# A change to a kernel

A Trainium2 kernel in raw Bass. Each change is traced through the code before it is run; then its result is given, and at the end why.

## The inputs

From the reference program:

~~~python
kernel_name = 'mk_conv_preact_d1_conv_nhwc128_34a615'
_drawn_inputs = setup_inputs
def setup_inputs(seed: int = 0):
    np.random.seed(seed)
    _w = jnp.asarray
    def _rec_inputs():
        import jax
        import jax.numpy as jnp
        _gk = jax.random.key(seed)
        x = -1.904e-05 + 0.9999 * jax.random.normal(jax.random.fold_in(_gk, 1), (8, 200, 288, 128), jnp.float32)
        return x
    x = _rec_inputs()
    def _L0_conv_setup():
        import jax, jax.numpy as jnp
        import numpy as np
        B, N, L, D, K = (8, 200, 288, 128, 128)
        key = jax.random.key(seed)
        ks = jax.random.split(key, 6)
        s = 1.0 / np.sqrt(D)
        return {'X': jax.random.normal(ks[0], (B, N, L, D), dtype=jnp.float32), 'pattern': jax.random.normal(ks[1], (K, D), dtype=jnp.float32), 'Wq': jax.random.normal(ks[2], (D, D), dtype=jnp.float32) * s, 'bq': jax.random.normal(ks[3], (D,), dtype=jnp.float32) * s, 'Wk': jax.random.normal(ks[4], (D, D), dtype=jnp.float32) * s, 'bk': jax.random.normal(ks[5], (D,), dtype=jnp.float32) * s}
    _L0_conv_all = _L0_conv_setup()
    _L0_conv_in = {k: v for k, v in _L0_conv_all.items() if k in ('pattern', 'Wq', 'bq', 'Wk', 'bk', )}
    del _L0_conv_all
    return {
        "x": x,
        "L0_conv_pattern": _L0_conv_in["pattern"],
        "L0_conv_Wq": _L0_conv_in["Wq"],
        "L0_conv_bq": _L0_conv_in["bq"],
        "L0_conv_Wk": _L0_conv_in["Wk"],
        "L0_conv_bk": _L0_conv_in["bk"],
    }
def setup_inputs(seed=0):
    import zlib
    import numpy as np
    out = dict(_drawn_inputs(seed))
    spreads = {}
    factors = {'L0_conv_bq': 4.64, 'L0_conv_bk': 8.0}
    for name, (base, spread) in spreads.items():
        noise = np.random.default_rng([zlib.crc32(name.encode()), seed]).standard_normal(out[name].shape)
        drawn = base * np.exp(spread * noise) if base else spread * noise
        out[name] = jnp.asarray(drawn.astype(out[name].dtype))
    for name, factor in factors.items():
        out[name] = (out[name] * factor).astype(out[name].dtype)
    return out
~~~

## The kernel

This version passes the check below.

~~~python
from contextlib import ExitStack
import concourse.bass as bass
from concourse import mybir
ALU = mybir.AluOpType
ACT = mybir.ActivationFunctionType
F32 = mybir.dt.float32
AX_X = mybir.AxisListType.X
P = 128
TILES = 3
GROUP_CHUNK = 3
CHUNK_T = TILES * GROUP_CHUNK
SLAB_CHUNKS = 5
SLABS = 10
SLAB_BUFS = 6
PAIRS = SLABS // 2
HELD_FROM = 7
CHUNKS = SLABS * SLAB_CHUNKS
HELD = (SLABS - HELD_FROM) * SLAB_CHUNKS
AGAIN = CHUNKS - HELD
XBUFS = 5
STEPS = CHUNKS * GROUP_CHUNK
NG = 32
EPS = 1e-5
RING = 3
BANKS = 2
LOWEST = -3.0e38
TURN_LAG = 3
MIX_LAG = 4
RECIP_LAG = 3
STATS_STEPS = 134
SUM_AT, MEAN_AT, SQUARES_AT, MOMENTS_AT, SCALE_AT = 137, 139, 142, 144, 147
POOL_VARIANCES_AT, POOL_SQUARES_AT, POOL_RSTD_AT = 133, 136, 141
NORM_PE, NORM_DVE, NORM_POOL = 3, 9, 4
def program(nc, x, pattern, Wq, bq, Wk, bk, out):
    B, H, W_, C = x.shape
    K = pattern.shape[0]
    assert C == P and K == P
    tokens = H * W_
    assert tokens == P * CHUNKS * CHUNK_T
    assert AGAIN % XBUFS == 0 and SLABS + SLAB_BUFS >= HELD_FROM + SLABS - HELD_FROM
    CW = C // NG
    W1 = C + 1
    inv_sqrt_d = float(C) ** -0.5
    half_count = 2 * SLAB_CHUNKS * CHUNK_T * CW // 2
    means = PAIRS * 2
    G = B * STEPS
    SPARE = TILES * K
    x_chunks = x.rearrange("b h w c -> (b h w c)").rearrange("(n p f) -> n p f", p=P, f=CHUNK_T * C)
    out_chunks = out.rearrange("b h w c -> (b h w c)").rearrange("(n p f) -> n p f", p=P, f=CHUNK_T * C)
    with ExitStack() as ctx:
        def sb(name, shape, dt=F32):
            return ctx.enter_context(nc.sbuf_tensor(name, shape, dt))
        def sem(name):
            return ctx.enter_context(nc.semaphore(name))
        slab = sb("slab", [P, SLAB_BUFS, SLAB_CHUNKS, CHUNK_T * C])
        x_sb = sb("x_sb", [P, XBUFS, CHUNK_T * C])
        xT_sb = sb("xT_sb", [P, RING, TILES * P])
        shift_sb = sb("shift_sb", [P, RING, TILES * K])
        top = sb("top", [P, RING, TILES])
        prob_sb = sb("prob_sb", [P, RING, TILES * P])
        y_sb = sb("y_sb", [P, RING, TILES * C])
        rsum = sb("rsum", [P, RING, TILES])
        ident = sb("ident", [P, P])
        mean_w = sb("mean_w", [P, P])
        pat_aug = sb("pat_aug", [P, W1])
        Wq_sb = sb("Wq_sb", [P, C])
        Wk_sb = sb("Wk_sb", [P, C])
        bq_sb = sb("bq_sb", [P, 1])
        bk_sb = sb("bk_sb", [P, 1])
        WkT_sb = sb("WkT_sb", [P, P])
        patT_sb = sb("patT_sb", [P, P])
        patkT_sb = sb("patkT_sb", [P, K])
        A_sb = sb("A_sb", [P, K])
        bias_c = sb("bias_c", [P, K])
        M_sb = sb("M_sb", [P, 2, K])
        bias_sb = sb("bias_sb", [P, K])
        stats = sb("stats", [P, NG, PAIRS, 6])
        mean_sum = sb("mean_sum", [P, NG])
        dev = sb("dev", [P, NG, means])
        dev2 = sb("dev2", [P, NG, means])
        spread = sb("spread", [P, NG, means])
        spread_sum = sb("spread_sum", [P, NG])
        by_channel = sb("by_channel", [P, 2, NG, CW])
        neg_mean = sb("neg_mean", [P, 1])
        var_eps = sb("var_eps", [P, 1])
        minus_half = sb("minus_half", [P, 1])
        part_weight = sb("part_weight", [P, NG])
        rstd = sb("rstd", [P, 1])
        def banks(name):
            return ctx.enter_context(nc.psum_tensor(name, [P, BANKS, 512], F32))
        xT_ps = banks("xT_ps")
        logit_ps = banks("logit_ps")
        turn_ps = banks("turn_ps")
        mix_ps = banks("mix_ps")
        x_turned = sem("x_turned")
        x_cols = sem("x_cols")
        logits_ready = sem("logits_ready")
        maxed = sem("maxed")
        shifted = sem("shifted")
        logits_turned = sem("logits_turned")
        probs = sem("probs")
        mixed = sem("mixed")
        recips = sem("recips")
        scaled = sem("scaled")
        added = sem("added")
        x_loaded = [sem(f"x_loaded{i}") for i in range(XBUFS)]
        out_stored = [sem(f"out_stored{i}") for i in range(2)]
        slab_loaded = [sem(f"slab_loaded{i}") for i in range(SLAB_BUFS)]
        pair_used = sem("pair_used")
        consts_loaded = sem("consts_loaded")
        pool_const = sem("pool_const")
        vec_const = sem("vec_const")
        set_pe = sem("set_pe")
        set_dve = sem("set_dve")
        norm_pe = sem("norm_pe")
        norm_dve = sem("norm_dve")
        norm_pool = sem("norm_pool")
        block = ctx.enter_context(nc.Block())
        def wait_group(eng, done, g):
            if g >= 0:
                eng.wait_ge(done, g + 1)
        def input_chunk(a):
            return AGAIN + a if a < HELD else a - HELD
        def chunk_place(b, a):
            if a < HELD:
                return slab[:, (SLABS * b + HELD_FROM + a // SLAB_CHUNKS) % SLAB_BUFS, a % SLAB_CHUNKS, :]
            return x_sb[:, (a - HELD) % XBUFS, :]
        def group_columns(g):
            b, k = divmod(g, STEPS)
            cols = slice(k % GROUP_CHUNK * TILES * C, (k % GROUP_CHUNK + 1) * TILES * C)
            return chunk_place(b, k // GROUP_CHUNK)[:, cols]
        def tile(ap, buf, t, width=P, step=P):
            return ap[:, buf, t * step:t * step + width]
        @block.sync
        def _(sp):
            def load_piece(b, j, i):
                buf = (SLABS * b + j) % SLAB_BUFS
                sp.dma_start(slab[:, buf, i, :],
                             x_chunks[b * CHUNKS + j * SLAB_CHUNKS + i]).then_inc(slab_loaded[buf], 16)
            def wait_pair(b, p):
                sp.wait_ge(pair_used, b * PAIRS + p + 1)
            def load_again(b, i):
                sp.dma_start(x_sb[:, i % XBUFS, :], x_chunks[b * CHUNKS + i]).then_inc(x_loaded[i % XBUFS], 16)
            def wait_stored(w):
                sp.wait_ge(out_stored[w % 2], (w // 2 + 1) * 16)
            for j in range(SLABS):
                if j >= SLAB_BUFS and j % 2 == 0:
                    wait_pair(0, (j - SLAB_BUFS) // 2)
                for i in range(SLAB_CHUNKS):
                    load_piece(0, j, i)
            for i in range(XBUFS):
                load_again(0, i)
            for j in range(3):
                if j != 1:
                    wait_pair(0, (j + SLABS - SLAB_BUFS) // 2)
                for i in range(SLAB_CHUNKS):
                    load_piece(1, j, i)
            def refill(w):
                b, a = divmod(w, CHUNKS)
                if a < HELD:
                    if b + 1 < B:
                        load_piece(b + 1, 3 + a // SLAB_CHUNKS, a % SLAB_CHUNKS)
                else:
                    nxt = a - HELD + XBUFS
                    if nxt < AGAIN:
                        load_again(b, nxt)
                    elif b + 1 < B:
                        load_again(b + 1, nxt - AGAIN)
            def load_ahead(b, a):
                at = a - 2 * SLAB_CHUNKS
                if at < 0 or at >= 7 * SLAB_CHUNKS:
                    return
                j, i = 6 + at // SLAB_CHUNKS, at % SLAB_CHUNKS
                to = b + 1 + j // SLABS
                if to >= B:
                    return
                if i == 0:
                    wait_pair(b + 1, (j - SLAB_BUFS) // 2)
                load_piece(to, j % SLABS, i)
            for w in range(B * CHUNKS):
                b, a = divmod(w, CHUNKS)
                wait_group(sp, added, w * GROUP_CHUNK + GROUP_CHUNK - 1)
                sp.dma_start(out_chunks[b * CHUNKS + input_chunk(a)],
                             chunk_place(b, a)).then_inc(out_stored[w % 2], 16)
                wait_stored(w)
                refill(w)
                load_ahead(b, a)
        @block.gpsimd
        def _(pool):
            pool.memset(part_weight[:, :], 1.0 / half_count).then_inc(pool_const, 1)
            pool.memset(ident[:, :], 0.0).then_inc(pool_const, 1)
            pool.memset(mean_w[:, :], 1.0 / (P * means)).then_inc(pool_const, 1)
            pool.memset(minus_half[:, :], -0.5).then_inc(pool_const, 1)
            pool.wait_ge(pool_const, 4)
            pool.affine_select(out=ident[:, :], in_=ident[:, :], compare_op=ALU.not_equal, fill=1.0,
                               base=0, pattern=[[-1, P]], channel_multiplier=1).then_inc(pool_const, 1)
            def own_variances(b):
                pool.wait_ge(norm_dve, b * NORM_DVE + 1)
                own = stats[:, :, :, :].rearrange("p g s (h f) -> p g (s h) f", f=3)[:, :, :, 2]
                weight = part_weight[:, :].unsqueeze(2).broadcast_to((P, NG, means))
                pool.tensor_tensor(spread[:, :, :], own, weight, ALU.mult).then_inc(norm_pool, 1)
            def squares(b):
                pool.wait_ge(norm_dve, b * NORM_DVE + 3)
                pool.tensor_tensor(dev2[:, :, :], dev[:, :, :], dev[:, :, :], ALU.mult).then_inc(norm_pool, 1)
                pool.wait_ge(norm_pool, b * NORM_POOL + 2)
                pool.tensor_tensor(spread[:, :, :], spread[:, :, :], dev2[:, :, :], ALU.add).then_inc(norm_pool, 1)
            def inverse_std(b):
                pool.wait_ge(norm_dve, b * NORM_DVE + 7)
                pool.tensor_tensor(rstd[:, :], var_eps[:, :], minus_half[:, :], ALU.pow).then_inc(norm_pool, 1)
            own_variances(0)
            squares(0)
            inverse_std(0)
            for g in range(G):
                b, k = divmod(g, STEPS)
                if b + 1 < B:
                    if k == POOL_VARIANCES_AT:
                        own_variances(b + 1)
                    if k == POOL_SQUARES_AT:
                        squares(b + 1)
                    if k == POOL_RSTD_AT:
                        inverse_std(b + 1)
                wait_group(pool, scaled, g)
                pool.tensor_tensor(group_columns(g), group_columns(g), y_sb[:, g % RING, :],
                                   ALU.add).then_inc(added, 1)
        @block.scalar
        def _(act):
            for dst, src in ((Wk_sb[:, :], Wk), (pat_aug[:, 0:C], pattern), (Wq_sb[:, :], Wq),
                             (bq_sb[:, :], bq.rearrange("(p a) -> p a", a=1)),
                             (bk_sb[:, :], bk.rearrange("(p a) -> p a", a=1))):
                act.dma_start(dst, src).then_inc(consts_loaded, 16)
            def evacuate_x(g):
                wait_group(act, logits_ready, g - RING)
                act.wait_ge(x_turned, g + 1)
                act.activation(xT_sb[:, g % RING, :], xT_ps[:, g % BANKS, 0:TILES * P],
                               ACT.Copy).then_inc(x_cols, 1)
            def scale(g):
                wait_group(act, added, g - RING)
                act.wait_ge(recips, g + 1)
                for t in range(TILES):
                    last = act.activation(tile(y_sb, g % RING, t), tile(mix_ps, g % BANKS, t, C, W1),
                                          ACT.Copy, scale=rsum[:, g % RING, t:t + 1])
                last.then_inc(scaled, 1)
            def exponential(g):
                wait_group(act, mixed, g - RING)
                act.wait_ge(logits_turned, g + 1)
                act.activation(prob_sb[:, g % RING, :], turn_ps[:, g % BANKS, 0:TILES * P],
                               ACT.Exp).then_inc(probs, 1)
            for s in range(G + MIX_LAG + 1):
                if s < G:
                    evacuate_x(s)
                if 0 <= s - MIX_LAG - 1 < G:
                    scale(s - MIX_LAG - 1)
                if 0 <= s - TURN_LAG < G:
                    exponential(s - TURN_LAG)
        @block.vector
        def _(dve):
            dve.memset(pat_aug[:, C:W1], 1.0).then_inc(vec_const, 1)
            dve.wait_ge(set_pe, 1)
            dve.tensor_copy(WkT_sb[:, :], xT_ps[:, 0, 0:P]).then_inc(set_dve, 1)
            dve.tensor_copy(patT_sb[:, :], xT_ps[:, 0, P:2 * P]).then_inc(set_dve, 1)
            dve.wait_ge(set_pe, 2)
            dve.tensor_scalar(patkT_sb[:, :], logit_ps[:, 0, 0:K], bk_sb[:, 0:1], None, ALU.add).then_inc(set_dve, 1)
            dve.wait_ge(set_pe, 3)
            dve.tensor_scalar(A_sb[:, :], turn_ps[:, 0, 0:K], inv_sqrt_d, None, ALU.mult).then_inc(set_dve, 1)
            dve.tensor_scalar(bias_c[:, :], turn_ps[:, 0, K:2 * K], inv_sqrt_d, None, ALU.mult).then_inc(set_dve, 1)
            def pair_stats(b, p, group):
                first = (SLABS * b + 2 * p) % SLAB_BUFS
                if group == 0:
                    for j in (2 * p, 2 * p + 1):
                        turn = (SLABS * b + j) // SLAB_BUFS + 1
                        dve.wait_ge(slab_loaded[(SLABS * b + j) % SLAB_BUFS], 16 * SLAB_CHUNKS * turn)
                view = slab[:, first:first + 2].rearrange("p s i (t g e) -> p (s i t) g e", g=NG, e=CW)
                done = dve.bn_stats(stats[:, group, p, :], view[:, :, group, :])
                if group == NG - 1:
                    done.then_inc(pair_used, 1)
            part = stats[:, :, :, :].rearrange("p g s (h f) -> p g (s h) f", f=3)
            def link(b, step, ins):
                ins.then_inc(norm_dve, 1)
                dve.wait_ge(norm_dve, b * NORM_DVE + step)
            def by_channels(b, step, i, s):
                link(b, step, dve.tensor_copy(by_channel[:, i], s[:, :].unsqueeze(2).broadcast_to((P, NG, CW))))
            def sum_of_means(b):
                dve.wait_ge(pair_used, (b + 1) * PAIRS)
                link(b, 1, dve.tensor_reduce(mean_sum[:, :], part[:, :, :, 1], AX_X, ALU.add))
                by_channels(b, 2, 0, mean_sum)
            def deviations(b):
                dve.wait_ge(norm_pe, b * NORM_PE + 1)
                mean = logit_ps[:, MEAN_AT % BANKS, SPARE:SPARE + NG].unsqueeze(2).broadcast_to((P, NG, means))
                link(b, 3, dve.tensor_tensor(dev[:, :, :], part[:, :, :, 1], mean, ALU.subtract))
            def sum_of_squares(b):
                dve.wait_ge(norm_pool, b * NORM_POOL + 3)
                link(b, 4, dve.tensor_reduce(spread_sum[:, :], spread[:, :, :], AX_X, ALU.add))
                by_channels(b, 5, 1, spread_sum)
            def moments(b):
                dve.wait_ge(norm_pe, b * NORM_PE + 2)
                got = logit_ps[:, MOMENTS_AT % BANKS, SPARE:SPARE + 2]
                link(b, 6, dve.tensor_scalar(neg_mean[:, :], got[:, 0:1], -1.0, None, ALU.mult))
                link(b, 7, dve.tensor_scalar(var_eps[:, :], got[:, 1:2], EPS, None, ALU.add))
            def scale_rows(b):
                dve.wait_ge(norm_pool, (b + 1) * NORM_POOL)
                link(b, 8, dve.tensor_scalar(M_sb[:, b % 2, :], A_sb[:, :], rstd[:, 0:1], None, ALU.mult))
            def bias(b):
                dve.wait_ge(norm_pe, b * NORM_PE + 3)
                link(b, 9, dve.tensor_tensor(bias_sb[:, :], logit_ps[:, 0, SPARE:SPARE + K], bias_c[:, :], ALU.add))
            def largest(g):
                for t in range(TILES):
                    own = tile(logit_ps, g % BANKS, t)
                    last = dve.tensor_tensor_reduce(own, own, bias_sb[:, :], 1.0, LOWEST, ALU.add, ALU.max,
                                                    top[:, g % RING, t:t + 1])
                last.then_inc(maxed, 1)
            def shift(g):
                wait_group(dve, logits_turned, g - RING)
                dve.wait_ge(maxed, g + 1)
                dve.tensor_tensor(shift_sb[:, g % RING, :].rearrange("p (t k) -> p t k", t=TILES),
                                  logit_ps[:, g % BANKS, 0:TILES * K].rearrange("p (t k) -> p t k", t=TILES),
                                  top[:, g % RING, :].unsqueeze(2).broadcast_to((P, TILES, K)),
                                  ALU.subtract).then_inc(shifted, 1)
            def reciprocal(g):
                wait_group(dve, scaled, g - RING)
                dve.wait_ge(mixed, g + 1)
                sums = mix_ps[:, g % BANKS, 0:TILES * W1].rearrange("p (t c) -> p t c", t=TILES)[:, :, C]
                dve.reciprocal(rsum[:, g % RING, :], sums).then_inc(recips, 1)
            def stats_due(b, k):
                if b + 1 >= B or k >= STATS_STEPS:
                    return []
                lo, hi = (PAIRS * NG * i // STATS_STEPS for i in (k, k + 1))
                return [divmod(i, NG) for i in range(lo, hi)]
            for p in range(PAIRS):
                for group in range(NG):
                    pair_stats(0, p, group)
            sum_of_means(0)
            deviations(0)
            sum_of_squares(0)
            moments(0)
            scale_rows(0)
            bias(0)
            for g in range(G):
                b, k = divmod(g, STEPS)
                due = stats_due(b, k)
                dve.wait_ge(logits_ready, g + 1)
                if k == 0 and b > 0:
                    bias(b)
                if k == MOMENTS_AT and b + 1 < B:
                    moments(b + 1)
                largest(g)
                for p, group in due[:1]:
                    pair_stats(b + 1, p, group)
                shift(g)
                if g >= RECIP_LAG:
                    reciprocal(g - RECIP_LAG)
                for p, group in due[1:]:
                    pair_stats(b + 1, p, group)
                if b + 1 < B:
                    if k == SUM_AT:
                        sum_of_means(b + 1)
                    if k == MEAN_AT:
                        deviations(b + 1)
                    if k == SQUARES_AT:
                        sum_of_squares(b + 1)
                    if k == SCALE_AT:
                        scale_rows(b + 1)
            for g in range(G - RECIP_LAG, G):
                reciprocal(g)
        @block.tensor
        def _(pe):
            pe.wait_ge(consts_loaded, 16 * 5)
            pe.wait_ge(pool_const, 5)
            pe.wait_ge(vec_const, 1)
            pe.transpose(xT_ps[:, 0, 0:P], Wk_sb[:, :], ident[:, :])
            pe.transpose(xT_ps[:, 0, P:2 * P], pat_aug[:, 0:C], ident[:, :]).then_inc(set_pe, 1)
            pe.wait_ge(set_dve, 2)
            pe.matmul(logit_ps[:, 0, 0:K], WkT_sb[:, :], patT_sb[:, :], start=True, stop=True).then_inc(set_pe, 1)
            pe.wait_ge(set_dve, 3)
            pe.matmul(turn_ps[:, 0, 0:K], Wq_sb[:, :], patkT_sb[:, :], start=True, stop=True)
            pe.matmul(turn_ps[:, 0, K:2 * K], bq_sb[:, :].broadcast_to((P, P)), patkT_sb[:, :],
                      start=True, stop=True).then_inc(set_pe, 1)
            pe.wait_ge(set_dve, 5)
            def mean_product(b):
                pe.wait_ge(norm_dve, b * NORM_DVE + 1)
                pe.matmul(logit_ps[:, MEAN_AT % BANKS, SPARE:SPARE + NG], mean_w[:, :], mean_sum[:, :],
                          start=True, stop=True).then_inc(norm_pe, 1)
            def moment_products(b):
                pe.wait_ge(norm_dve, b * NORM_DVE + 5)
                for i in range(2):
                    last = pe.matmul(logit_ps[:, MOMENTS_AT % BANKS, SPARE + i:SPARE + i + 1],
                                     by_channel[:, i].rearrange("p g e -> p (g e)"),
                                     mean_w[:, 0:1], start=True, stop=True)
                last.then_inc(norm_pe, 1)
            def bias_product(b):
                pe.wait_ge(norm_dve, b * NORM_DVE + 8)
                pe.matmul(logit_ps[:, 0, SPARE:SPARE + K], neg_mean[:, :].broadcast_to((P, P)),
                          M_sb[:, b % 2, :], start=True, stop=True).then_inc(norm_pe, 1)
            def turn_x(g):
                b, k = divmod(g, STEPS)
                a = k // GROUP_CHUNK
                if a >= HELD and k % GROUP_CHUNK == 0:
                    i = a - HELD
                    pe.wait_ge(x_loaded[i % XBUFS], (b * (AGAIN // XBUFS) + i // XBUFS + 1) * 16)
                wait_group(pe, x_cols, g - BANKS)
                x_now = group_columns(g)
                for t in range(TILES):
                    last = pe.transpose(tile(xT_ps, g % BANKS, t), x_now[:, t * C:(t + 1) * C], ident[:, :])
                last.then_inc(x_turned, 1)
            def logits(g):
                b, k = divmod(g, STEPS)
                wait_group(pe, shifted, g - BANKS)
                if b + 1 < B:
                    if k == MEAN_AT:
                        mean_product(b + 1)
                    if k == MEAN_AT + BANKS:
                        pe.wait_ge(norm_dve, (b + 1) * NORM_DVE + 3)
                    if k == MOMENTS_AT:
                        moment_products(b + 1)
                if k == 0 and b > 0:
                    bias_product(b)
                pe.wait_ge(x_cols, g + 1)
                for t in range(TILES):
                    last = pe.matmul(tile(logit_ps, g % BANKS, t), tile(xT_sb, g % RING, t), M_sb[:, b % 2, :],
                                     start=True, stop=True)
                last.then_inc(logits_ready, 1)
            def turn_logits(g):
                wait_group(pe, probs, g - BANKS)
                pe.wait_ge(shifted, g + 1)
                for t in range(TILES):
                    last = pe.transpose(tile(turn_ps, g % BANKS, t), tile(shift_sb, g % RING, t), ident[:, :])
                last.then_inc(logits_turned, 1)
            def mix(g):
                wait_group(pe, scaled, g - BANKS)
                pe.wait_ge(probs, g + 1)
                for t in range(TILES):
                    last = pe.matmul(tile(mix_ps, g % BANKS, t, W1, W1), tile(prob_sb, g % RING, t), pat_aug[:, :],
                                     start=True, stop=True)
                last.then_inc(mixed, 1)
            mean_product(0)
            moment_products(0)
            bias_product(0)
            pe.wait_ge(norm_dve, NORM_DVE)
            for s in range(G + MIX_LAG):
                if s < G:
                    turn_x(s)
                if 0 <= s - 1 < G:
                    logits(s - 1)
                if 0 <= s - TURN_LAG < G:
                    turn_logits(s - TURN_LAG)
                if 0 <= s - MIX_LAG < G:
                    mix(s - MIX_LAG)
_INS = ['x', 'L0_conv_pattern', 'L0_conv_Wq', 'L0_conv_bq', 'L0_conv_Wk', 'L0_conv_bk']
_OUTS = [((8, 200, 288, 128), 'float32')]
def kernel(**inputs):
    import numpy as _np
    import concourse.bacc as _bacc
    from concourse import mybir as _mybir
    from concourse.bass_utils import run_bass_kernel_spmd as _run
    nc = _bacc.Bacc("TRN2", target_bir_lowering=False, num_devices=1)
    arrays, args = {}, []
    for name in _INS:
        a = _np.ascontiguousarray(inputs[name])
        arrays[f"in_{name}_dram"] = a
        args.append(nc.dram_tensor(f"in_{name}_dram", a.shape, _mybir.dt.from_np(a.dtype), kind="ExternalInput").ap())
    for i, (shape, dtype) in enumerate(_OUTS):
        dt = _mybir.dt.from_np(_np.dtype(dtype))
        args.append(nc.dram_tensor(f"out_{i}_dram", shape, dt, kind="ExternalOutput").ap())
    program(nc, *args)
    r = _run(nc, [arrays], core_ids=[0])
    got = tuple(r.results[0][f"out_{i}_dram"] for i in range(len(_OUTS)))
    return got[0]
~~~

## The check

Each version is built for the chip and then run in the instruction-level simulator with its race detector on. The run must end, and the outputs must be finite and agree with the reference within bounds. A version can fail by a data race, a semaphore race, a deadlock, NaN or inf, wrong values, a read of memory that it has not written, or a refusal by the build. The simulator fills memory that was never written with NaN and refuses most reads of bytes that still belong to an earlier tile.

## Change 1, to the kernel above

~~~diff
--- before.py
+++ after.py
@@ -11,13 +11,13 @@
 CHUNK_T = TILES * GROUP_CHUNK
 SLAB_CHUNKS = 5
 SLABS = 10
-SLAB_BUFS = 6
-PAIRS = SLABS // 2
+SLAB_BUFS = 5
 HELD_FROM = 7
 CHUNKS = SLABS * SLAB_CHUNKS
 HELD = (SLABS - HELD_FROM) * SLAB_CHUNKS
 AGAIN = CHUNKS - HELD
-XBUFS = 5
+XBUFS = 10
+AHEAD_FROM = 24
 STEPS = CHUNKS * GROUP_CHUNK
 NG = 32
 EPS = 1e-5
@@ -27,7 +27,7 @@
 TURN_LAG = 3
 MIX_LAG = 4
 RECIP_LAG = 3
-STATS_STEPS = 134
+STATS_FROM = (0, 13, 28, 43, 58, 71, 84, 97, 109, 122, 134)
 SUM_AT, MEAN_AT, SQUARES_AT, MOMENTS_AT, SCALE_AT = 137, 139, 142, 144, 147
 POOL_VARIANCES_AT, POOL_SQUARES_AT, POOL_RSTD_AT = 133, 136, 141
 NORM_PE, NORM_DVE, NORM_POOL = 3, 9, 4
@@ -37,12 +37,12 @@
     assert C == P and K == P
     tokens = H * W_
     assert tokens == P * CHUNKS * CHUNK_T
-    assert AGAIN % XBUFS == 0 and SLABS + SLAB_BUFS >= HELD_FROM + SLABS - HELD_FROM
+    assert SLABS == 2 * SLAB_BUFS
     CW = C // NG
     W1 = C + 1
     inv_sqrt_d = float(C) ** -0.5
-    half_count = 2 * SLAB_CHUNKS * CHUNK_T * CW // 2
-    means = PAIRS * 2
+    half_count = SLAB_CHUNKS * CHUNK_T * CW // 2
+    means = SLABS * 2
     G = B * STEPS
     SPARE = TILES * K
     x_chunks = x.rearrange("b h w c -> (b h w c)").rearrange("(n p f) -> n p f", p=P, f=CHUNK_T * C)
@@ -74,7 +74,7 @@
         bias_c = sb("bias_c", [P, K])
         M_sb = sb("M_sb", [P, 2, K])
         bias_sb = sb("bias_sb", [P, K])
-        stats = sb("stats", [P, NG, PAIRS, 6])
+        stats = sb("stats", [P, NG, SLABS, 6])
         mean_sum = sb("mean_sum", [P, NG])
         dev = sb("dev", [P, NG, means])
         dev2 = sb("dev2", [P, NG, means])
@@ -106,7 +106,7 @@
         x_loaded = [sem(f"x_loaded{i}") for i in range(XBUFS)]
         out_stored = [sem(f"out_stored{i}") for i in range(2)]
         slab_loaded = [sem(f"slab_loaded{i}") for i in range(SLAB_BUFS)]
-        pair_used = sem("pair_used")
+        slab_used = sem("slab_used")
         consts_loaded = sem("consts_loaded")
         pool_const = sem("pool_const")
         vec_const = sem("vec_const")
@@ -123,7 +123,7 @@
             return AGAIN + a if a < HELD else a - HELD
         def chunk_place(b, a):
             if a < HELD:
-                return slab[:, (SLABS * b + HELD_FROM + a // SLAB_CHUNKS) % SLAB_BUFS, a % SLAB_CHUNKS, :]
+                return slab[:, (HELD_FROM + a // SLAB_CHUNKS) % SLAB_BUFS, a % SLAB_CHUNKS, :]
             return x_sb[:, (a - HELD) % XBUFS, :]
         def group_columns(g):
             b, k = divmod(g, STEPS)
@@ -134,32 +134,31 @@
         @block.sync
         def _(sp):
             def load_piece(b, j, i):
-                buf = (SLABS * b + j) % SLAB_BUFS
+                buf = j % SLAB_BUFS
                 sp.dma_start(slab[:, buf, i, :],
                              x_chunks[b * CHUNKS + j * SLAB_CHUNKS + i]).then_inc(slab_loaded[buf], 16)
-            def wait_pair(b, p):
-                sp.wait_ge(pair_used, b * PAIRS + p + 1)
+            def wait_used(b, j):
+                sp.wait_ge(slab_used, b * SLABS + j + 1)
             def load_again(b, i):
                 sp.dma_start(x_sb[:, i % XBUFS, :], x_chunks[b * CHUNKS + i]).then_inc(x_loaded[i % XBUFS], 16)
             def wait_stored(w):
                 sp.wait_ge(out_stored[w % 2], (w // 2 + 1) * 16)
             for j in range(SLABS):
-                if j >= SLAB_BUFS and j % 2 == 0:
-                    wait_pair(0, (j - SLAB_BUFS) // 2)
+                if j >= SLAB_BUFS:
+                    wait_used(0, j - SLAB_BUFS)
                 for i in range(SLAB_CHUNKS):
                     load_piece(0, j, i)
             for i in range(XBUFS):
                 load_again(0, i)
-            for j in range(3):
-                if j != 1:
-                    wait_pair(0, (j + SLABS - SLAB_BUFS) // 2)
+            for j in range(HELD_FROM - SLAB_BUFS):
+                wait_used(0, j + SLAB_BUFS)
                 for i in range(SLAB_CHUNKS):
                     load_piece(1, j, i)
             def refill(w):
                 b, a = divmod(w, CHUNKS)
                 if a < HELD:
                     if b + 1 < B:
-                        load_piece(b + 1, 3 + a // SLAB_CHUNKS, a % SLAB_CHUNKS)
+                        load_piece(b + 1, HELD_FROM - SLAB_BUFS + a // SLAB_CHUNKS, a % SLAB_CHUNKS)
                 else:
                     nxt = a - HELD + XBUFS
                     if nxt < AGAIN:
@@ -167,15 +166,15 @@
                     elif b + 1 < B:
                         load_again(b + 1, nxt - AGAIN)
             def load_ahead(b, a):
-                at = a - 2 * SLAB_CHUNKS
-                if at < 0 or at >= 7 * SLAB_CHUNKS:
+                at = a - AHEAD_FROM
+                if at < 0 or at >= (SLABS - HELD_FROM + 2) * SLAB_CHUNKS:
                     return
-                j, i = 6 + at // SLAB_CHUNKS, at % SLAB_CHUNKS
+                j, i = SLAB_BUFS + at // SLAB_CHUNKS, at % SLAB_CHUNKS
                 to = b + 1 + j // SLABS
                 if to >= B:
                     return
                 if i == 0:
-                    wait_pair(b + 1, (j - SLAB_BUFS) // 2)
+                    wait_used(b + 1, j - SLAB_BUFS)
                 load_piece(to, j % SLABS, i)
             for w in range(B * CHUNKS):
                 b, a = divmod(w, CHUNKS)
@@ -263,16 +262,13 @@
             dve.wait_ge(set_pe, 3)
             dve.tensor_scalar(A_sb[:, :], turn_ps[:, 0, 0:K], inv_sqrt_d, None, ALU.mult).then_inc(set_dve, 1)
             dve.tensor_scalar(bias_c[:, :], turn_ps[:, 0, K:2 * K], inv_sqrt_d, None, ALU.mult).then_inc(set_dve, 1)
-            def pair_stats(b, p, group):
-                first = (SLABS * b + 2 * p) % SLAB_BUFS
+            def slab_stats(b, j, group):
                 if group == 0:
-                    for j in (2 * p, 2 * p + 1):
-                        turn = (SLABS * b + j) // SLAB_BUFS + 1
-                        dve.wait_ge(slab_loaded[(SLABS * b + j) % SLAB_BUFS], 16 * SLAB_CHUNKS * turn)
-                view = slab[:, first:first + 2].rearrange("p s i (t g e) -> p (s i t) g e", g=NG, e=CW)
-                done = dve.bn_stats(stats[:, group, p, :], view[:, :, group, :])
+                    dve.wait_ge(slab_loaded[j % SLAB_BUFS], 16 * SLAB_CHUNKS * (b * 2 + j // SLAB_BUFS + 1))
+                view = slab[:, j % SLAB_BUFS].rearrange("p i (t g e) -> p (i t) g e", g=NG, e=CW)
+                done = dve.bn_stats(stats[:, group, j, :], view[:, :, group, :])
                 if group == NG - 1:
-                    done.then_inc(pair_used, 1)
+                    done.then_inc(slab_used, 1)
             part = stats[:, :, :, :].rearrange("p g s (h f) -> p g (s h) f", f=3)
             def link(b, step, ins):
                 ins.then_inc(norm_dve, 1)
@@ -280,7 +276,7 @@
             def by_channels(b, step, i, s):
                 link(b, step, dve.tensor_copy(by_channel[:, i], s[:, :].unsqueeze(2).broadcast_to((P, NG, CW))))
             def sum_of_means(b):
-                dve.wait_ge(pair_used, (b + 1) * PAIRS)
+                dve.wait_ge(slab_used, (b + 1) * SLABS)
                 link(b, 1, dve.tensor_reduce(mean_sum[:, :], part[:, :, :, 1], AX_X, ALU.add))
                 by_channels(b, 2, 0, mean_sum)
             def deviations(b):
@@ -321,13 +317,14 @@
                 sums = mix_ps[:, g % BANKS, 0:TILES * W1].rearrange("p (t c) -> p t c", t=TILES)[:, :, C]
                 dve.reciprocal(rsum[:, g % RING, :], sums).then_inc(recips, 1)
             def stats_due(b, k):
-                if b + 1 >= B or k >= STATS_STEPS:
+                if b + 1 >= B or k >= STATS_FROM[SLABS]:
                     return []
-                lo, hi = (PAIRS * NG * i // STATS_STEPS for i in (k, k + 1))
-                return [divmod(i, NG) for i in range(lo, hi)]
-            for p in range(PAIRS):
+                j = max(i for i in range(SLABS) if STATS_FROM[i] <= k)
+                at, span = k - STATS_FROM[j], STATS_FROM[j + 1] - STATS_FROM[j]
+                return [(j, group) for group in range(NG * at // span, NG * (at + 1) // span)]
+            for j in range(SLABS):
                 for group in range(NG):
-                    pair_stats(0, p, group)
+                    slab_stats(0, j, group)
             sum_of_means(0)
             deviations(0)
             sum_of_squares(0)
@@ -343,13 +340,13 @@
                 if k == MOMENTS_AT and b + 1 < B:
                     moments(b + 1)
                 largest(g)
-                for p, group in due[:1]:
-                    pair_stats(b + 1, p, group)
+                for j, group in due[:1]:
+                    slab_stats(b + 1, j, group)
                 shift(g)
                 if g >= RECIP_LAG:
                     reciprocal(g - RECIP_LAG)
-                for p, group in due[1:]:
-                    pair_stats(b + 1, p, group)
+                for j, group in due[1:]:
+                    slab_stats(b + 1, j, group)
                 if b + 1 < B:
                     if k == SUM_AT:
                         sum_of_means(b + 1)
~~~

### Trace

1. The diff, hunk by hunk.
 - Constants: `SLAB_BUFS` 6→5, `PAIRS` dropped, `XBUFS` 5→10, new `AHEAD_FROM = 24`, and `STATS_FROM` replaces `STATS_STEPS`.
 - The assert on `AGAIN % XBUFS` becomes `SLABS == 2 * SLAB_BUFS`; `half_count` 180→90 and `means` 10→20.
 - `stats` grows to 10 records per group; `dev`, `dev2` and `spread` double.
 - Semaphore `pair_used` becomes `slab_used`.
 - `chunk_place` and `load_piece` index the slab by `j % 5`.
 - sp prologue: a wait per slab, ten x loads, two slabs of batch 1.
 - `refill` loads slabs from `HELD_FROM - SLAB_BUFS` = 2.
 - `load_ahead` starts at chunk 24, covers 25 pieces, and starts at slab 5.
 - `slab_stats` covers one slab per statistic, with a new `slab_loaded` threshold.
 - `stats_due` and the loops follow `STATS_FROM`.

2. Space. One chunk is 9·128·4 = 4608 bytes per partition. Slab 25·4608 = 115200 plus x_sb 10·4608 = 46080 gives 161280, as before. The four rings take 18432 and `top`/`rsum` 72. Constants and weights through `bias_sb` take 6668, reaching 186452. `stats` adds 7680, `mean_sum` 128, the three deviation tiles 7680, `spread_sum` 128, `by_channel` 1024, the four columns 16 and `part_weight` 128. The sum is 203236 against about 208 KiB usable on trn2 per the Trainium skill's page on SBUF. It fits with over 9 KiB left.

3. Statistics arithmetic. One slab view is `p (i t) g e` with 5·9 = 45 tokens of 4 channels, 180 values, so each of the even and odd halves holds 90, equal to the new `half_count`. `part` merges 10 records by 2 halves = 20 = `means`, and `mean_w` uses 1/(128·20). The weights agree.

4. Slab mapping. Slabs 7, 8, 9 sit in buffers 2, 3, 4; `chunk_place` gives (7 + a//5) % 5 = 2, 3, 4. The prologue puts batch 1's slabs 0 and 1 into buffers 0 and 1 after `wait_used(0, 5)` and `wait_used(0, 6)`. `refill` at a = 0..14 puts slabs 2, 3, 4 into buffers 2, 3, 4, each piece after `wait_stored(w)` for that same piece. No overwrite arises up to here.

5. Does each slab of batch 1 arrive before DVE asks for it in batch 0's loop? Group 0 of slab j is due at k = `STATS_FROM[j]`.
 - j = 0 at k = 0 and j = 1 at k = 13: loaded by the prologue.
 - j = 2 at k = 28: pieces issued after chunks 0..4, the last needing `added` for group 14.
 - j = 3 at k = 43: last piece needs group 29.
 - j = 4 at k = 58: last piece needs group 44.
 These five make progress; the required group is well behind k.

6. j = 5 at k = 71. `stats_due(0, 71)`: at = 0, span = 13, groups range(0, 32//13 = 2), so group 0 is `due[:1]`. Its line is `dve.wait_ge(slab_loaded[j % SLAB_BUFS], 16 * SLAB_CHUNKS * (b * 2 + j // SLAB_BUFS + 1))` with b = 1, j = 5: `slab_loaded[0]` ≥ 80·(2+1+1) = 320. Loads counted on buffer 0 so far are batch 0 slab 0 (80), batch 0 slab 5 (160) and batch 1 slab 0 (240). The missing 80 must come from batch 1 slab 5.

7. Who issues batch 1 slab 5? `refill` only loads slabs 2 to 4. `load_ahead` has `at = a - AHEAD_FROM`, so piece 0 goes at a = 24 and piece 4 at a = 28. Each comes after `wait_group(sp, added, w * GROUP_CHUNK + GROUP_CHUNK - 1)`: w = 24 needs group 74, w = 28 needs group 86. The store wait and the sp queue order put every one of the five loads behind those waits.

8. Can group 86 be added while DVE stands at k = 71? The `due[:1]` call precedes `shift(g)`, so `shifted` stops at 71 (groups 0..70). `turn_logits(71)` waits `shifted` ≥ 72, so `probs`, `mixed`, `recips` and `scaled` for 71 never come. Moreover `reciprocal(g - RECIP_LAG)` last ran for group 67, so ACT scales at most group 67 and Pool adds at most group 67. The sp queue then finishes w = 21 (group 65) and stays on w = 22, which needs group 68. `load_ahead` has issued nothing. DVE waits for sp, sp for Pool, Pool for ACT, ACT for DVE: a closed cycle that no schedule escapes.

9. Is there another source for the count? `load_again` increments `x_loaded`, and no other instruction increments `slab_loaded[0]`. The threshold of 320 is unreachable at that point.

10. Remaining `load_ahead` coverage. The limit (10−7+2)·5 = 25 gives j = 5..9 only, so `j // SLABS` is always 0 and slabs 0 and 1 of batch 2 are loaded by nobody. `slab_loaded[0]` would stop at 320 while batch 2 asks for 400. That is a second hang, reached much later.

11. x_sb ring. AGAIN = 35 and 35 % 10 = 5. Inside batch 0, `load_again(0, i + 10)` after chunk i reuses its own slot. At w = 40 (i = 25, slot 5) `nxt` = 35 leads to `load_again(1, 0)` into slot 0, where chunk 30 still waits for w = 45. The write is unordered with the read at group 135. It is a real race, but sp never passes w = 22, so the simulator does not reach it.

12. Could anything before k = 71 fail? The prologue's waits on `slab_used` order buffers 0..4 against their second loads; DVE ends batch 0 statistics before the loop; `x_loaded[i]` loads up to slot reuse are each after that slot's store. The `bn_stats` operand keeps its four-channel rows in SBUF. In-loop writes of `stats` for batch 1 follow `sum_of_means(0)` and `deviations(0)`, whose `link` waits finish on DVE, and Pool's read is before `scale_rows(0)`, which waits `norm_pool` ≥ 4. These close.

13. Weighing. Three faults stand: the cycle at group 71 of batch 0, the missing slabs of batch 2, and the x_sb slot clash at w = 40. The first is certain and is met before the others. The forecast is a hang with DVE on `slab_loaded[0]` ≥ 320.

Verdict before the run: it deadlocks (chance of passing: 2 in 100).

### Result

The version deadlocked.

~~~text
DeadlockException: Deadlock detected!
simulate(): machine quiescent with 21 timeline(s) still parked — deadlock:
  core 0 I-18816: parked on SemWait { wait: SyncWait { sync_type: semaphore, id: 123, ant_name: Some("slab_loaded0"), wait_mode: sem_ge_imm, wait_value: Some(320), wait_reg: None }, receive_overhead_ns: 7 }
  core 0 I-2069: parked on SemWait { wait: SyncWait { sync_type: semaphore, id: 109, ant_name: Some("scaled"), wait_mode: sem_ge_imm, wait_value: Some(69), wait_reg: None }, receive_overhead_ns: 35 }
  core 0 I-218: parked on SemWait { wait: SyncWait { sync_type: semaphore, id: 110, ant_name: Some("added"), wait_mode: sem_ge_imm, wait_value: Some(69), wait_reg: None }, receive_overhead_ns: 0 }
[cut]
~~~

## Trying a fix

Steps 6 to 8 found this: `slab_loaded0` at 320 is DVE's wait for slab 5, `scaled` at 69 Pool's for group 68, `added` at 69 sp's for chunk 22. The printed message is cut. Earlier load-ahead cures it; steps 10 and 11 need mending too.

~~~diff
--- before.py
+++ after.py
@@ -18,5 +18,5 @@
 AGAIN = CHUNKS - HELD
 XBUFS = 10
-AHEAD_FROM = 24
+AHEAD_FROM = 10
 STEPS = CHUNKS * GROUP_CHUNK
 NG = 32
@@ -125,5 +125,5 @@
             if a < HELD:
                 return slab[:, (HELD_FROM + a // SLAB_CHUNKS) % SLAB_BUFS, a % SLAB_CHUNKS, :]
-            return x_sb[:, (a - HELD) % XBUFS, :]
+            return x_sb[:, (b * AGAIN + a - HELD) % XBUFS, :]
         def group_columns(g):
             b, k = divmod(g, STEPS)
@@ -141,5 +141,6 @@
                 sp.wait_ge(slab_used, b * SLABS + j + 1)
             def load_again(b, i):
-                sp.dma_start(x_sb[:, i % XBUFS, :], x_chunks[b * CHUNKS + i]).then_inc(x_loaded[i % XBUFS], 16)
+                r = b * AGAIN + i
+                sp.dma_start(x_sb[:, r % XBUFS, :], x_chunks[b * CHUNKS + i]).then_inc(x_loaded[r % XBUFS], 16)
             def wait_stored(w):
                 sp.wait_ge(out_stored[w % 2], (w // 2 + 1) * 16)
@@ -168,5 +169,5 @@
             def load_ahead(b, a):
                 at = a - AHEAD_FROM
-                if at < 0 or at >= (SLABS - HELD_FROM + 2) * SLAB_CHUNKS:
+                if at < 0 or at >= HELD_FROM * SLAB_CHUNKS:
                     return
                 j, i = SLAB_BUFS + at // SLAB_CHUNKS, at % SLAB_CHUNKS
@@ -392,6 +393,6 @@
                 a = k // GROUP_CHUNK
                 if a >= HELD and k % GROUP_CHUNK == 0:
-                    i = a - HELD
-                    pe.wait_ge(x_loaded[i % XBUFS], (b * (AGAIN // XBUFS) + i // XBUFS + 1) * 16)
+                    r = b * AGAIN + a - HELD
+                    pe.wait_ge(x_loaded[r % XBUFS], (r // XBUFS + 1) * 16)
                 wait_group(pe, x_cols, g - BANKS)
                 x_now = group_columns(g)
~~~

Slab 5 now goes out at chunks 10 to 14, needing group 44 against group 71; slab 9 needs group 104 against 122. The 35 pieces end at chunk 44 and include the next batch's slabs 0 and 1. A running index gives each x load the slot that its predecessor freed, with a matching count. Space is unchanged. The remaining risk is code after group 71 that the first run never reached. Chance of passing: 90 in 100.

The patched version passed the check.

The run confirms that the cycle is gone and that all batches finish with right values and no reported race; the patched version was not run on a chip. The patch cures the fault and keeps slab-wise statistics, five slab buffers and ten x slots. It gives up the change's late start of the load-ahead. The extended limit and the running x index were not tested alone, so neither of these two mends is proven by itself.

## Why change 1 failed

The deciding rule comes from the code: a load must not wait for progress that cannot come until the consumer it feeds has run. The kernel before the change kept it with `at = a - 2 * SLAB_CHUNKS`: slab 7's last piece, at a = 19, needed group 59, while pair 3 was first due at k = 81. A chip would hang too; the Trainium skill's page on debugging hangs names unsatisfiable semaphore waits as a cause.

The trace in hindsight. The forecast was right; steps 6 to 8 decided it, and they hold.

Step 10's second hang was never reached in the failing version but is real in the code: 25 pieces end at slab 9. The patched version has `at >= HELD_FROM * SLAB_CHUNKS`, 35 pieces. Step 11's slot clash, also not reached, follows too. The patched version numbers the x loads across batches with `r = b * AGAIN + i`, and `chunk_place` and the wait in `turn_x` use the same numbering. Before the change, `AGAIN % XBUFS == 0` made the numbering within a batch sufficient.

To carry over. When a change delays prefetches issued from a queue that waits on the pipeline's own output, compare for each prefetched slab the last group its final piece waits for with the last group that can finish while its first consumer is parked. Also count that every slab of the next batches has an issuer.
